# A change to a kernel

A Trainium2 kernel in raw Bass. Each change is traced through the code before it is run; then its result is given, and at the end why.

## The inputs

From the reference program:

~~~python
kernel_name = 'mk_xattn_ffn_d1_seqx_r2_4f4bd9'
~~~

The reference program's inputs, by name, type and shape:

~~~text
x: float32 [8, 512, 2048]
ctx_4096: float32 [8, 512, 2048]
L0_ffn_A_w: float32 [512, 2048]
L0_ffn_B_w: float32 [2048, 512]
L0_ffn_Wq_w: float32 [16, 2048]
L0_ffn_keys: float32 [64, 16]
~~~

## The kernel

This version passes the check below. Parts that the changes do not touch are left out, as marked.

~~~python
from contextlib import ExitStack
import numpy as np
import concourse.bass as bass
from concourse import mybir
F32 = mybir.dt.float32
F32R = mybir.dt.float32r
ALU = mybir.AluOpType
ACT = mybir.ActivationFunctionType
B, L, D = 8, 512, 2048
P = 128
CH = 512
GPB = D // CH
GROUPS = B * GPB
LT = L // P
CT = CH // P
# ... lines 16 to 22 left out
KD = D // P
KN = NFFN // P
PARTS = 8
RING = 4
ROWS = np.concatenate([np.arange(P), 511 - np.arange(P), 255 - np.arange(P), 256 + np.arange(P)])
LAST_ROW = P
def transform_tables():
    H = L // 2
    p = np.arange(P)
    cos, sin, pi = np.cos, np.sin, np.pi
    def alt(n):
        return 1.0 - 2.0 * (n % 2)
    cyc = [2 * p, 2 * p + 1]
    neg = [8 * p + 1, 8 * p + 5]
    fwd = []
    for par in range(2):
        th = 2 * pi * np.outer(p + 0.5, cyc[par]) / L
# ... lines 40 to 46 left out
    for par in range(2):
        near = 2 * pi * np.outer(p + 0.5, neg[par]) / (2 * L)
        far = 2 * pi * np.outer(255 - p + 0.5, neg[par]) / (2 * L)
# ... lines 50 to 52 left out
    ones = -np.stack([sin(2 * pi * np.outer(t, neg[par]) / (2 * L)).sum(0) for par in range(2)], 1)
    evens, odds = [], []
    for par in range(2):
        even = 2.0 * cos(2 * pi * np.outer(cyc[par], np.arange(P + 1)) / L) / L
        odd = -2.0 * sin(2 * pi * np.outer(cyc[par], np.arange(P + 1)) / L) / L
        odd[:, 0] = 0.0
        if par == 0:
            even[0] = alt(np.arange(P + 1)) / L
            odd[0] = 0.0
            even -= even[:, P:]
# ... lines 63 to 93 stand in the diff
    neg_cos, neg_sin = ([both(fn, neg[par], 2 * L) for par in range(2)] for fn in (cos, sin))
    for half, n in enumerate((p, 255 - p)):
        cyc_cos[0][half][0] /= 2
        cyc_sin[0][half][0] = alt(n) / (2 * L)
    back = []
    for sign, tabs in ((1, (neg_sin[0], neg_sin[1], cyc_cos[0])), (-1, (neg_cos[0], neg_cos[1], cyc_sin[0])),
                       (-1, (neg_sin[0], neg_sin[1], cyc_cos[1])), (1, (neg_cos[0], neg_cos[1], cyc_sin[1]))):
        back += [(near + sign * far) / 2 for near, far in tabs]
# ... lines 102 to 107 left out
def build_program(nc, x, ctx, a_w, b_w, wq_w, keys, tables, out):
    with ExitStack() as st:
        place = [st]
        def sb(name, shape, dt=F32):
            return place[0].enter_context(nc.sbuf_tensor(name, shape, dt))
# ... lines 113 to 117 left out
        def sem(name):
            return st.enter_context(nc.semaphore(name))
        ident, pace = sb("ident", [P, P]), sb("pace", [P, 32])
        sum_x, square_x = sb("sum_x", [P, LT, GPB]), sb("square_x", [P, LT, GPB])
        total_x, near_mean = sb("total_x", [P, 3, LT]), sb("near_mean", [P, LT])
        bn_x, norm_x = sb("bn_x", [P, LT, GPB, 6]), [sb(f"norm_x{n}", [P, LT, 2]) for n in range(2)]
        rstd2, shift2 = sb("rstd2", [P, TT]), sb("shift2", [P, TT])
        early = ExitStack()
        place[0] = early
        xfs, v_cyc, v_neg = [None, None], [None, None], [None, None]
# ... lines 128 to 140 stand in the diff
        ones, rstd, shift = sb("ones", [P, 2]), sb("rstd", [P, LT]), sb("shift", [P, LT])
        consts = sb("consts", [P, 1 + 2 * LT])
        top, exp_top = sb("top", [P, CT, 16]), sb("exp_top", [P, CT, TOPK])
        neg_max, exp_sum, inv_sum = sb("neg_max", [P, CT]), sb("exp_sum", [P, CT]), sb("inv_sum", [P, CT])
        evac_ps = [ps(f"evac{s}", [P, CH]) for s in range(2)]
        lag_ps = ps("lag", [P, 2, L])
        pair_ps = ps("pair", [P, 4, CH])
# ... lines 148 to 168 left out
        start_loaded = [sem(f"start_loaded{n}") for n in range(GPB)]
        tables_loaded, fwd_loaded, tables_split, x0_half = (
            sem("tables_loaded"), sem("fwd_loaded"), sem("tables_split"), sem("x0_half"))
        stat_loaded, stat_used = sem("stat_loaded"), sem("stat_used")
        stat_summed, near_done, var_step = sem("stat_summed"), sem("near_done"), sem("var_step")
        norm_step, root_done, norm_ready = sem("norm_step"), sem("root_done"), sem("norm_ready")
        consts_set, squares_summed = sem("consts_set"), sem("squares_summed")
        x_loaded = [sem(f"x_loaded{n}") for n in range(2)]
# ... lines 177 to 183 stand in the diff
        lag_ready, cos_copied, lag_folded, low_copied, corr_summed = (
            sem("lag_ready"), sem("cos_copied"), sem("lag_folded"), sem("low_copied"), sem("corr_summed"))
        topk_step, exp_done, inv_done, picked = sem("topk_step"), sem("exp_done"), sem("inv_done"), sem("picked")
        first_put, cyc_summed, odd_summed = sem("first_put"), sem("cyc_summed"), sem("odd_summed")
        weighted, w_folded, first_folded = sem("weighted"), sem("w_folded"), sem("first_folded")
        even_copied, att_done, stored = sem("even_copied"), sem("att_done"), sem("stored")
        rows_loaded = [[sem(f"rows_loaded{n}_{h}") for h in range(2)] for n in range(RING)]
        small_loaded, xin_loaded, out_stored = sem("small_loaded"), sem("xin_loaded"), sem("out_stored")
        cin_loaded, c_added = sem("cin_loaded"), sem("c_added")
        part_loaded = [sem(f"part_loaded{n}") for n in range(PARTS)]
        part_hi, part_lo = sem("part_hi"), sem("part_lo")
# ... lines 195 to 205 left out
        ctx_t = ctx.rearrange("b (j p) d -> b p j d", p=P)
# ... lines 207 to 212 left out
        def quarter(r, off):
            return (3 + r + off) % GPB, (3 + r + off) // GPB
        def at_group(arr, k, r, off):
            q, later = quarter(r, off)
# ... lines 217 to 222 stand in the diff
            return isinstance(i, int) and i == n
        def evac_cyc(i, n):
            return n if is_step(i, 0) else 12 * i - 4 + n
        def evac_neg(i, n):
            return 4 + n if is_step(i, 0) else 12 * i + n
# ... lines 228 to 251 left out
        W_BLOCKS = (2, 3, 0, 1)
        W_FOLDS = 14
        SPLITS = 2
        def folded_of(g, t):
            return first_folded if g == GROUPS - 1 and t < 2 else w_folded
# ... lines 257 to 266 left out
        HALVES = (slice(0, D // 2), slice(D // 2, D))
# ... lines 268 to 291 left out
        def _(sp):
            def load_x(k, r, off):
# ... lines 294 to 299 stand in the diff
                sp.dma_start(v_last[:], row.broadcast_to((P, CH))).then_inc(last_loaded, 16)
            def load_stat(k, r, dst, signal):
                sp.dma_start(dst, x_t[bass.ds(k + 2, 1), :, :, r * CH:(r + 1) * CH]
                             .rearrange("o p j c -> (o p) j c")).then_inc(signal, 16)
            for q, buf in enumerate((e[:], pick[:], p_f[:], r_f[:, 4:8, :])):
                load_stat(-2, q, buf, start_loaded[q])
                if q == 1:
                    load_v(-1, 1, 0)
            sp.dma_start(fwd[:].rearrange("p n m -> p (n m)"), tables["fwd"]).then_inc(fwd_loaded, 16)
            sp.dma_start(ones[:], tables["ones"]).then_inc(fwd_loaded, 16)
            load_last(-1, 1, 0)
            load_stat(-1, 0, stat_in[:], stat_loaded)
# ... lines 312 to 318 stand in the diff
                if is_step(i, 0):
                    sp.wait_ge(stat_used, LT * 2)
                    load_stat(-1, 1, stat_in[:], stat_loaded)
                if i + 2 < GROUPS:
# ... lines 323 to 334 stand in the diff
                        if b:
                            sp.wait_ge(odd_summed, 16 * i)
# ... lines 337 to 342 left out
                if b:
                    sp.wait_ge(att_done, i)
                    sp.dma_start(at_group(att_t, k, r, -1), att_sb[:]).then_inc(stored, 16)
            def load_part(n):
                sp.dma_start(part_of(n, a_in, b_in), a_w[n] if n < 4 else b_w[n - 4]).then_inc(part_loaded[n], 16)
            def load_rows(k, j, h):
                slot = j % RING
# ... lines 350 to 362 left out
            def last_group(i):
                sp.wait_ge(stored, 16 * GPB)
                sp.wait_ge(pair_ready, pair_x(i - 1, 1) + 1)
                sp.wait_ge(stat_used, LT * (1 + GPB * (B - 1)))
                for h in range(2):
                    load_rows(0, 0, h)
                load_others(0, 0, 0)
                sp.wait_ge(v_ready, i + 1)
                for h in range(2):
                    load_rows(0, 1, h)
                sp.wait_ge(pair_ready, pair_x(i, 1) + 1)
                load_part(0)
                sp.wait_ge(evac_dve, 2 * i + 2)
# ... lines 376 to 379 left out
                sp.wait_ge(prod_ready, prod_w(i, 3) + 1)
# ... lines 381 to 422 left out
        def _(pe):
# ... lines 424 to 427 left out
            def turn_tile(t, q):
# ... lines 429 to 440 left out
                for m in range(4):
                    last = nc.tensor.transpose(tp_ps[bank_of(t, q)][:, m, :], xn[:, (4 * q + m) * P:(4 * q + m + 1) * P], ident[:])
                last.then_inc(tp_ready, 1)
            def queries(t, q):
# ... lines 445 to 451 left out
                for j in range(4):
                    last = nc.tensor.matmul(sc_ps[32 * j:32 * j + 32, 0:P], wq[:, 4 * q + j, :], xt_full[:, q % 2, j, :],
# ... lines 454 to 456 left out
            def body(k, r, a, b, f, s):
# ... lines 458 to 468 left out
                def x_spectrum(n):
# ... lines 470 to 478 left out
                    for part, (t, fold) in enumerate(((4, 0), (1, 3)) if n == 0 else ((2, 2), (3, 1))):
                        last = nc.tensor.matmul(pair_ps[:, 2 * n + part, :], fwd[:, t, :], xfs[i % 2][:, fold, :], start=True, stop=True)
                    last.then_inc(pair_ready, 1)
                def ctx_negacyclic(blocks):
                    for n in blocks:
                        if n < 3:
                            pe.wait_ge(evac_act, 6 * i + 3 + n)
                        else:
                            pe.wait_ge(evac_dve, 2 * i + 1)
                        t = 5 + 4 * (n // 2) + 2 * (n % 2)
                        first, second = (3, 1) if n % 2 == 0 else (0, 2)
                        nc.tensor.matmul(evac_ps[n % 2][:], fwd[:, t, :], v[:, first, :], start=True, stop=False)
                        nc.tensor.matmul(evac_ps[n % 2][:], fwd[:, t + 1, :], v[:, second, :], start=False, stop=True).then_inc(evac_ready, 1)
                def turn_last():
                    pe.wait_ge(first_folded, W_FOLDS // 2)
                    for l in (0, 3, 1, 2):
# ... lines 495 to 505 stand in the diff
                        pe.wait_ge(tables_loaded, 16 * 4)
                    if is_step(i, GROUPS):
                        turn_last()
                        return
                    pe.wait_ge(w_folded, W_FOLDS * i)
                    for l in range(LT):
                        if l == 0 and a:
                            pe.wait_ge(evac_act, 6 * i + 6)
                        elif l == 1 and a:
                            pe.wait_ge(prod_ready, prod_x(i, 1) + 1)
                        elif l == 1:
                            pe.wait_ge(att_done, i - 1)
# ... lines 518 to 524 stand in the diff
                    return nc.tensor.matmul(lag_ps[:, t % 2, cols], p_f[:, row, t * P:(t + 1) * P], lags[:, cols],
                                            start=True, stop=True)
                def first_corr():
                    if is_step(i, 0):
                        pe.wait_ge(tables_loaded, 16 * 4)
                    pe.wait_ge(add_done, add_x(i, 0) + 1)
                    pe.wait_ge(dc_ready, i + 1)
                    for t in (0, 1):
                        if not is_step(i, 0):
                            pe.wait_ge(picked, CT * (i - 1) + 3 + t)
# ... lines 535 to 546 left out
                def weights_spectrum(n):
                    blk = W_BLOCKS[n]
                    if n >= 2:
                        pe.wait_ge(prod_ready, prod_w(i, n - 2) + 1)
                    elif a:
                        pe.wait_ge(prod_ready, prod_x(i, n) + 1)
                    elif n == 0:
                        pe.wait_ge(even_copied, i - 1)
                    else:
# ... lines 556 to 569 stand in the diff
                    return nc.tensor.matmul(pair_ps[:, bank, :], back[:, 3 * bank + n, :], r_f[:, row, :], start=n == 0, stop=n == 2)
                if is_step(i, 1):
# ... lines 572 to 575 left out
                elif a:
# ... lines 577 to 622 left out
            def tile_step(u, k, r, a, b, f):
# ... lines 624 to 629 left out
                if b:
# ... lines 631 to 633 left out
                    for m in range(KN):
                        last = nc.tensor.transpose(zt_ps[:, m, :], zg[:, m * P:(m + 1) * P], ident[:])
                    last.then_inc(zt_ready, 1)
                if a:
                    pe.wait_ge(tp_hi, tp_at(u, 3) + 1)
                    pe.wait_ge(tp_lo, tp_at(u, 3) + 1)
                    for kt in range(KD):
# ... lines 641 to 645 left out
                        last = split_mm(z_ps[:], xt[:, 0, kt, :], xt[:, 1, kt, :], a_hi[:, kt, :], a_lo[:, kt, :],
# ... lines 647 to 650 left out
                def out_bank(q):
# ... lines 652 to 656 left out
                    for m in range(KN):
                        last = split_mm(out_ps[q % 2][:], zt_hi[:, m, :], zt_lo[:, m, :],
# ... lines 659 to 678 left out
        def _(dve):
# ... lines 680 to 697 left out
            def first_normalizers():
                mv, y = norm_x
                near, root = y[:, :, 0], y[:, :, 1]
# ... lines 701 to 737 left out
            def tile_low(t, q):
                dve.wait_ge(tp_hi, tp_at(t, q) + 1)
                part = slice(4 * q, 4 * q + 4)
# ... lines 741 to 751 left out
            def tile_normalizer(t):
# ... lines 753 to 756 left out
                nc.vector.tensor_tensor(root2, root2, near2, ALU.mult).then_inc(stat2_step, 1)
                dve.wait_ge(stat2_step, 9 * t + 8)
                nc.vector.scalar_tensor_tensor(root2, root2, -0.5, near2, ALU.mult, ALU.mult).then_inc(stat2_step, 1)
                dve.wait_ge(stat2_step, 9 * t + 9)
                nc.vector.scalar_tensor_tensor(rstd2[:, col], root2, 1.5, near2, ALU.add, ALU.mult).then_inc(norm2_ready, 1)
                dve.wait_ge(norm2_ready, 2 * t + 1)
                nc.vector.scalar_tensor_tensor(shift2[:, col], mean2[:, 0:1], -1.0, rstd2[:, col],
                                               ALU.mult, ALU.mult).then_inc(norm2_ready, 1)
# ... lines 765 to 784 stand in the diff
                    dve.wait_ge(prod_ready, prod_x(i, 0) + 1)
                    dc = v_cyc[cur][0:1, 0, :]
                    nc.vector.tensor_tensor(dc, dc, lag_ps[0:1, 0, :], ALU.add).then_inc(dc_ready, 1)
                def sums_of(pair):
                    t = pair[0]
                    both = slice(t, t + 2)
                    cos_in = e[:, both, 0:2 * P].rearrange("p t (s n) -> p t s n", n=P)[:, :, :, 1:]
# ... lines 792 to 848 left out
                    statistics(stat_in, 0, 0)
                if a:
# ... lines 851 to 861 stand in the diff
                        hold(stat_used, LT * (1 + GPB))
                        dve.wait_ge(norm_ready, NORM_OPS)
# ... lines 864 to 873 left out
                if b:
                    for l in range(LT):
                        dve.wait_ge(w_hi_done, LT * (i - 1) + l + 1)
                        nc.vector.tensor_tensor(w_lo[:, l, :], turned(l), w_hi[:, l, :].bitcast(F32),
                                                ALU.subtract).then_inc(w_lo_done, 1)
# ... lines 879 to 883 left out
                if b:
                    for n in range(4):
# ... lines 886 to 901 stand in the diff
                            sums_of((0, 1))
# ... lines 903 to 1019 left out
        def _(act):
            def norm(k, r, off, tiles, src=None):
                for j in tiles:
                    t = slice(j, j + 1)
                    part = xfs[(3 + r + off) % 2][:, j, :]
# ... lines 1025 to 1066 left out
            def norm_tile(t, slot):
                act.wait_ge(norm2_ready, 2 * t + 2)
                col = bass.ds(t, 1)
                nc.scalar.activation(xn[:], rows[slot][:], ACT.Identity, bias=shift2[:, col],
                                     scale=rstd2[:, col]).then_inc(xn_ready, 1)
# ... lines 1072 to 1076 left out
            def body(k, r, a, b, f, s):
                i = 4 * k + 3 + r
                cur, before = (r + 1) % 2, r % 2
# ... lines 1080 to 1090 stand in the diff
                    act.wait_ge(pair_ready, pair_out(i, 0) + 1)
                    if not is_step(i, 1):
                        act.wait_ge(stored, 16 * (i - 1))
                    nc.scalar.activation(att_sb[:, 2:4, :], pair_ps[:, 0:2, :], ACT.Copy).then_inc(even_copied, 1)
                def weigh(g, t):
# ... lines 1096 to 1105 stand in the diff
                    act.wait_ge(lag_ready, CT * i + t + 2)
                    nc.scalar.activation(e[:, both, 0:2 * P], lag_ps[:, :, 0:2 * P], ACT.Copy).then_inc(cos_copied, 1)
                    act.wait_ge(lag_folded, corr_at(i, t, 1))
                    nc.scalar.activation(e[:, both, 2 * P:L].rearrange("p t (h n) -> p t h n", n=P),
                                         lag_ps[:].rearrange("p t (h s n) -> p t h s n", s=2, n=P)[:, :, :, 1, :],
                                         ACT.Copy).then_inc(low_copied, 1)
# ... lines 1112 to 1118 left out
                if a:
                    if b and not is_step(i, 1):
                        act.wait_ge(prod_ready, prod_w(i - 1, 3) + 1)
                    for part in range(2):
                        evac_from(part, evac_cyc(i, part), v_cyc[cur][:, part, :])
# ... lines 1124 to 1127 left out
                        top_exp(i - 1, t)
                if b and a and not is_step(i, 1):
# ... lines 1130 to 1138 stand in the diff
                if is_step(i, 0):
                    norm(k, r, 1, range(LT), pick)
# ... lines 1141 to 1147 stand in the diff
                    act.wait_ge(last_loaded, 16 * (i + 1))
# ... lines 1149 to 1157 stand in the diff
                        nc.scalar.activation(w_hi[:, l, :], turned(l), ACT.Copy).then_inc(w_hi_done, 1)
                if a:
# ... lines 1160 to 1163 left out
                    norm_inputs(k, r, 2)
                    norm(k, r, 2, range(LT))
# ... lines 1166 to 1172 stand in the diff
                    row_squares(i + 2)
                elif b and i + 1 < GROUPS:
# ... lines 1175 to 1178 left out
                if is_step(i, GROUPS):
                    tile_root(0)
                    act.wait_ge(prod_ready, prod_w(i - 1, 3) + 1)
                    part_high(0)
                    part_high(1)
                    act.wait_ge(lag_ready, CT * GROUPS)
                    part_high(2)
                    act.wait_ge(prod_ready, prod_w(i, 1) + 1)
                    norm_tile(0, 0)
                    act.wait_ge(first_folded, W_FOLDS // 2)
                    act.wait_ge(w_folded, W_FOLDS * GROUPS - W_FOLDS // 2)
# ... lines 1190 to 1195 stand in the diff
                    for t in (0, 1):
                        top_exp(i, t)
# ... lines 1198 to 1204 stand in the diff
                    for t in (2, 3):
                        top_exp(i, t)
# ... lines 1207 to 1213 stand in the diff
                    for q in range(3):
                        tile_high(0, q)
# ... lines 1216 to 1265 left out
        @block.gpsimd
        def _(pool):
# ... lines 1268 to 1277 stand in the diff
                xf = xfs[g % 2]
# ... lines 1279 to 1313 stand in the diff
                done = 3 * (m - 2)
                pool.wait_ge(norm_step, NORM_STEPS * m + 1)
                nc.gpsimd.tensor_tensor(off, mean, near_mean[:], ALU.add).then_inc(var_step, 1)
                pool.wait_ge(squares_summed, m - 1)
                pool.wait_ge(var_step, done + 1)
                nc.gpsimd.tensor_tensor(squares, squares, consts[:, 1 + LT:1 + 2 * LT], ALU.mult).then_inc(var_step, 1)
                nc.gpsimd.tensor_tensor(off_square, off, off, ALU.mult).then_inc(var_step, 1)
                pool.wait_ge(var_step, done + 3)
                nc.gpsimd.tensor_tensor(var, squares, off_square, ALU.subtract).then_inc(norm_step, LT - 1)
            def normalizers(m):
                mv, y = norm_x
                near, root = y[:, :, 0], y[:, :, 1]
# ... lines 1326 to 1336 left out
            def add_half(t, k, j, h):
                slot = j % RING
                half = rows[slot][:, HALVES[h]]
                first, second, op = (half, cin[:], ALU.add if slot in (0, 3) else ALU.subtract)
                if slot == 1:
                    first, second = second, first
# ... lines 1343 to 1352 left out
            first = prod[:, 2:4, :, :].rearrange("p n s c -> p (n s) c")
            nc.gpsimd.tensor_tensor(first[:, 0:2, :], vf[:, 0:4:2, :], vf[:, 1:4:2, :], ALU.add)
            nc.gpsimd.tensor_tensor(first[:, 2:4, :], vf[:, 0:4:2, :], vf[:, 1:4:2, :], ALU.subtract).then_inc(v_half, 1)
            pool.wait_ge(v_half, 1)
            nc.gpsimd.tensor_tensor(vf[:, 0:2, :], first[:, 0:4:2, :], first[:, 1:4:2, :], ALU.add)
            nc.gpsimd.tensor_tensor(vf[:, 2:4, :], first[:, 0:4:2, :], first[:, 1:4:2, :], ALU.subtract).then_inc(v_ready, 1)
            second = r_f[:, 4:8, :]
            pool.wait_ge(x_ready, 1)
            pool.wait_ge(v1_loaded, 16)
            nc.gpsimd.tensor_tensor(second[:, 0:2, :], att_sb[:, 0:4:2, :], att_sb[:, 1:4:2, :], ALU.add)
            nc.gpsimd.tensor_tensor(second[:, 2:4, :], att_sb[:, 0:4:2, :], att_sb[:, 1:4:2, :], ALU.subtract).then_inc(v_half, 1)
# ... lines 1364 to 1378 stand in the diff
                    for n in range(2):
                        add_products(prod_x(i, n), n, p_f[:, 2 * n:2 * n + 2, :])
                if is_step(i, 0):
                    begin_fold_x(1)
                    end_fold_x(1)
                    pool.wait_ge(v_half, 2)
                    nc.gpsimd.tensor_tensor(att_sb[:, 0:2, :], second[:, 0:4:2, :], second[:, 1:4:2, :], ALU.add)
# ... lines 1386 to 1396 stand in the diff
                        add_products(prod_w(i, n), n, r_f[:, 2 * blk:2 * blk + 2, :])
                        if n == 0 and s and r == 3:
                            pool.wait_ge(normed, LT * (i + 2))
                            normalizers(k + 2)
# ... lines 1401 to 1419 stand in the diff
            def tile_step(u, k, r, a, b, f):
                if later_tile(u):
# ... lines 1422 to 1425 left out
def laid_out(name, a):
# ... lines 1427 to 1432 left out
    if name == "L0_ffn_Wq_w":
        wide = np.zeros((P, KD, 32), a.dtype)
# ... lines 1435 to 1439 left out
def kernel(**inputs):
# ... lines 1441 to 1446 left out
    for name in _INS:
        a = _np.ascontiguousarray(laid_out(name, _np.asarray(inputs[name])))
        arrays[f"in_{name}_dram"] = a
        args.append(nc.dram_tensor(f"in_{name}_dram", a.shape, _mybir.dt.from_np(a.dtype), kind="ExternalInput").ap())
# ... lines 1451 to 1457 left out
~~~

## The check

Each version is built for the chip and then run in the instruction-level simulator with its race detector on. The run must end, and the outputs must be finite and agree with the reference within bounds. A version can fail by a data race, a semaphore race, a deadlock, NaN or inf, wrong values, a read of memory that it has not written, or a refusal by the build. The simulator fills memory that was never written with NaN and refuses most reads of bytes that still belong to an earlier tile.

## Change 1, to the kernel above

~~~diff
--- before.py
+++ after.py
@@ -63,31 +63,28 @@
         evens.append(even)
         odds.append(odd)
     lags = [evens[0][:, :P], evens[1][:, :P], odds[1], odds[0][:, 1:P]]
-    near = [p, np.where(p == 0, P, H - p)]
     wts = []
     for par in range(2):
-        for fn in (cos, sin):
-            for half in range(2):
-                f = cyc[par].copy()
-                if par == 0:
-                    f[0] = H
-                m = fn(2 * pi * np.outer(near[half], f) / L)
-                if fn is cos:
-                    m -= 1.0
-                    if half == 0:
-                        m[0] = alt(f) - 1.0
-                elif half == 0:
-                    m[0] = 0.0
-                if par == 0 and fn is sin:
-                    m[:, 0] = 0.0
-                wts.append(m)
+        f = cyc[par].copy()
+        if par == 0:
+            f[0] = H
+        th = 2 * pi * np.outer(p, f) / L
+        c, s = cos(th), sin(th)
+        if par == 0:
+            c -= 1.0
+            c[0] = cos(pi * f / 2) - 1.0
+            s[0] = 0.0
+            s[:, 0] = 0.0
+        else:
+            s[0] = sin(pi * f / 2)
+        wts += [c, s]
     for par in range(2):
-        for fn in (cos, sin):
-            for half in range(2):
-                m = fn(2 * pi * np.outer(near[half], neg[par]) / (2 * L))
-                if half == 0 and fn is sin:
-                    m[0] = sin(pi * neg[par] / 2)
-                wts.append(m)
+        th = 2 * pi * np.outer(p, neg[par]) / (2 * L)
+        c, s = cos(th), sin(th)
+        rest_sum, rest_off, sum_sum, sum_off = (c + s) / 2, (c - s) / 2, (s + c) / 2 - 0.5, (s - c) / 2
+        rest_sum[0], rest_off[0] = cos(pi * neg[par] / 4), 1.0
+        sum_sum[0], sum_off[0] = sin(pi * neg[par] / 4) - 0.5, -0.5
+        wts += [rest_sum, rest_off, sum_sum, sum_off]
     def both(fn, f, length):
         return [2.0 * fn(2 * pi * np.outer(f, n + 0.5) / length) / (2 * L) for n in (p, 255 - p)]
     cyc_cos, cyc_sin = ([both(fn, cyc[par], L) for par in range(2)] for fn in (cos, sin))
@@ -128,13 +125,14 @@
         xfs[0], half_fold, stat_in = sb("xf0", [P, 4, CH]), sb("half_fold", [P, 4, CH]), sb("stat_in", [P, LT, CH])
         xfs[1], vf = sb("xf1", [P, 4, CH]), sb("vf", [P, 4, CH])
         fwd, v_last = sb("fwd", [P, 13, P]), sb("v_last", [P, CH])
-        v_cyc[0], v_neg[0] = sb("v_cyc0", [P, 6, CH]), sb("v_neg0", [P, 6, CH])
+        v_cyc[0], v_neg[0], ctx_sum = sb("v_cyc0", [P, 4, CH]), sb("v_neg0", [P, 4, CH]), sb("ctx_sum", [P, 4, CH])
         p_f, lags = sb("p_f", [P, 4, CH]), sb("lags", [P, L])
         sb("apart", [P, CH])
         e, pick = sb("e", [P, CT, L]), sb("pick", [P, CT, L])
-        v_neg[1], v_cyc[1] = sb("v_neg1", [P, 6, CH]), sb("v_cyc1", [P, 6, CH])
+        ctx_add, v_neg[1], v_cyc[1] = sb("ctx_add", [P, 4, CH]), sb("v_neg1", [P, 4, CH]), sb("v_cyc1", [P, 4, CH])
         w_hi, w_lo = sb("w_hi", [P, LT, CH], F32R), sb("w_lo", [P, LT, CH], F32R)
-        wts_hi, wts_lo = sb("wts_hi", [P, 16, P], F32R), sb("wts_lo", [P, 16, P], F32R)
+        wts_hi, wts_lo = sb("wts_hi", [P, 12, P], F32R), sb("wts_lo", [P, 12, P], F32R)
+        sb("apart2", [P, 8, P])
         prod = sb("prod", [P, 4, 2, CH])
         r_f, back = sb("r_f", [P, 8, CH]), sb("back", [P, 12, P])
         att_sb = sb("att_sb", [P, 4, CH])
@@ -177,7 +175,9 @@
         v_loaded, last_loaded, normed = sem("v_loaded"), sem("last_loaded"), sem("normed")
         v1_loaded = sem("v1_loaded")
         x_half, x_ready, v_half, v_ready = sem("x_half"), sem("x_ready"), sem("v_half"), sem("v_ready")
-        evac_ready, evac_act, evac_dve, minus_done = sem("evac_ready"), sem("evac_act"), sem("evac_dve"), sem("minus_done")
+        evac_ready, evac_act, evac_dve = sem("evac_ready"), sem("evac_act"), sem("evac_dve")
+        near_loaded, far_loaded, far_negated, ctx_summed = (
+            sem("near_loaded"), sem("far_loaded"), sem("far_negated"), sem("ctx_summed"))
         dc_scaled, dc_ready, dc_put = sem("dc_scaled"), sem("dc_ready"), sem("dc_put")
         w_hi_done, w_lo_done = sem("w_hi_done"), sem("w_lo_done")
         pair_ready, prod_ready, add_done = sem("pair_ready"), sem("prod_ready"), sem("add_done")
@@ -217,6 +217,12 @@
             return arr[bass.ds(k + later, 1), :, :, q * CH:(q + 1) * CH].rearrange("o p j c -> (o p) j c")
         def turned(l):
             return (evac_ps[0][:], pair_ps[:, 2, :], pair_ps[:, 3, :], evac_ps[1][:])[l]
+        SUM, OFF, REST_SUM, REST_OFF = range(4)
+        W_TERMS = (((0, SUM),), ((1, REST_OFF),)), (((2, OFF),), ((3, REST_SUM),)), \
+            (((4, REST_SUM), (5, REST_OFF)), ((6, SUM), (7, OFF))), (((8, REST_SUM), (9, REST_OFF)), ((10, SUM), (11, OFF)))
+        def lags_of(l, t):
+            src, start = ((pick, 0), (e, 2 * P), (pick, 2 * P), (e, 0))[l]
+            return src[:, t, start:start + P]
         def left_in(t):
             return evac_ps[t][:] if t < 2 else lag_ps[:, t - 2, :]
         def is_step(i, n):
@@ -294,6 +300,12 @@
                 sp.dma_start(xfs[(3 + r + off) % 2][:], at_group(x_t, k, r, off)).then_inc(x_loaded[(3 + r + off) % 2], 16)
             def load_v(k, r, off):
                 sp.dma_start(vf[:], at_group(ctx_t, k, r, off)).then_inc(v_loaded, 16)
+            def load_far(k, r, off):
+                sp.dma_start(ctx_add[:, 0:2, :], at_group(ctx_t, k, r, off)[:, 1:4:2, :]).then_inc(far_loaded, 16)
+            def load_near(k, r, off):
+                rows_of = at_group(ctx_t, k, r, off)[:, 0:4:2, :]
+                sp.dma_start(ctx_sum[:, 0:2, :], rows_of).then_inc(near_loaded, 16)
+                sp.dma_start(ctx_sum[:, 2:4, :], rows_of).then_inc(near_loaded, 16)
             def load_last(k, r, off):
                 q, later = quarter(r, off)
                 row = ctx[bass.ds(k + later, 1), LAST_ROW:LAST_ROW + 1, q * CH:(q + 1) * CH].rearrange("o p c -> (o p) c")
@@ -312,7 +324,7 @@
             sp.dma_start(att_sb[:], at_group(ctx_t, -1, 1, 1)).then_inc(v1_loaded, 16)
             sp.dma_start(lags[:], tables["lags"]).then_inc(tables_loaded, 16)
             sp.dma_start(ident[:], tables["ident"]).then_inc(tables_loaded, 16)
-            sp.dma_start(r_f[:, 0:4, :].rearrange("p n c -> p (n c)"), tables["wts"]).then_inc(tables_loaded, 16)
+            sp.dma_start(r_f[:, 0:3, :].rearrange("p n c -> p (n c)"), tables["wts"]).then_inc(tables_loaded, 16)
             sp.dma_start(back[:].rearrange("p n m -> p (n m)"), tables["back"]).then_inc(tables_loaded, 16)
             def body(k, r, a, b, f, s):
                 i = 4 * k + 3 + r
@@ -323,12 +335,18 @@
                     sp.wait_ge(pair_ready, pair_x(i, 1) + 1)
                     load_x(k, r, 2)
                 if f:
-                    if not is_step(i, 1):
+                    if is_step(i, 0):
                         sp.wait_ge(evac_ready, evac_neg(i, 3) + 1)
-                        load_v(k, r, 2 if is_step(i, 0) else 1)
+                        load_far(k, r, 2)
+                        load_near(k, r, 2)
                     sp.wait_ge(dc_scaled, i + 1)
                     sp.wait_ge(evac_dve, 2 * i + 2)
                     load_last(k, r, 1)
+                if i >= 1 and i + 2 < GROUPS:
+                    sp.wait_ge(ctx_summed, 16 * i)
+                    load_far(k, r, 2)
+                    sp.wait_ge(v_ready, i + 2)
+                    load_near(k, r, 2)
                 for g in (2,) if is_step(i, 0) else (3, 4) if is_step(i, 1) else (i + 3,):
                     if g < GPB * (B - 1):
                         sp.wait_ge(stat_used, LT * (g + 1))
@@ -495,11 +513,11 @@
                         if l == 1:
                             pe.wait_ge(att_done, i - 1)
                         for t in (0, 1):
-                            nc.tensor.transpose(turned(l)[:, t * P:(t + 1) * P], pick[:, t, l * P:(l + 1) * P], ident[:])
+                            nc.tensor.transpose(turned(l)[:, t * P:(t + 1) * P], lags_of(l, t), ident[:])
                     pe.wait_ge(w_folded, W_FOLDS * GROUPS - W_FOLDS // 2)
                     for l in range(LT):
                         for t in (2, 3):
-                            last = nc.tensor.transpose(turned(l)[:, t * P:(t + 1) * P], pick[:, t, l * P:(l + 1) * P], ident[:])
+                            last = nc.tensor.transpose(turned(l)[:, t * P:(t + 1) * P], lags_of(l, t), ident[:])
                         last.then_inc(evac_ready, 1)
                 def turn_weights():
                     if is_step(i, 1):
@@ -518,7 +536,7 @@
                         elif l == 3 and a:
                             pe.wait_ge(evac_dve, 2 * i + 2)
                         for t in range(CT):
-                            last = nc.tensor.transpose(turned(l)[:, t * P:(t + 1) * P], pick[:, t, l * P:(l + 1) * P], ident[:])
+                            last = nc.tensor.transpose(turned(l)[:, t * P:(t + 1) * P], lags_of(l, t), ident[:])
                         last.then_inc(evac_ready, 1)
                 def lag_share(t, row):
                     cols = (slice(0, P), slice(3 * P + 1, L), slice(P, 2 * P), slice(2 * P, 3 * P + 1))[row]
@@ -556,14 +574,13 @@
                         pe.wait_ge(att_done, i - 1)
                     if is_step(i, 1) and n == 0:
                         pe.wait_ge(tables_split, SPLITS)
-                    cos_in, sin_in = (0, 2) if blk < 2 else (2, 0)
-                    for part, first in sorted(enumerate((cos_in, sin_in)), key=lambda pf: pf[1]):
+                    for part in (1, 0):
+                        terms = W_TERMS[blk][part]
                         if n == 0:
-                            pe.wait_ge(w_lo_done, LT * (i - 1) + first + 2)
-                        for h in range(2):
-                            t = 4 * blk + 2 * part + h
+                            pe.wait_ge(w_lo_done, LT * (i - 1) + terms[-1][1] + 1)
+                        for t, l in terms:
                             last = split_mm(pair_ps[:, 2 * (n % 2) + part, :], wts_hi[:, t, :], wts_lo[:, t, :],
-                                            w_hi[:, first + h, :], w_lo[:, first + h, :], h == 0, h == 1)
+                                            w_hi[:, l, :], w_lo[:, l, :], t == terms[0][0], t == terms[-1][0])
                     last.then_inc(pair_ready, 1)
                 def out_row(bank, n):
                     row = ((5, 7, 0), (4, 6, 1), (5, 7, 2), (4, 6, 3))[bank][n]
@@ -765,20 +782,32 @@
             def body(k, r, a, b, f, s):
                 i = 4 * k + 3 + r
                 cur, before = (r + 1) % 2, r % 2
-                def products(first, pair, second, vs, plus_one):
-                    c_ps, s_ps = (pair_ps[:, 2 * pair + part, :].unsqueeze(1).broadcast_to((P, 2, CH)) for part in range(2))
-                    if plus_one:
-                        nc.vector.scalar_tensor_tensor(first, c_ps, 1.0, vs[:, 0:2, :], ALU.add, ALU.mult).then_inc(first_put, 1)
+                def of_pair(pair, part, wide=2):
+                    bank = pair_ps[:, 2 * pair + part, :]
+                    return bank.unsqueeze(1).broadcast_to((P, 2, CH)) if wide == 2 else bank
+                def products_x(n):
+                    cos_v, turned_v = v_cyc[cur][:, 2 * n:2 * n + 2, :], v_cyc[cur][:, 2 * n:2 * n + 2, :][:, ::-1, :]
+                    nc.vector.tensor_tensor(p_f[:, 2 * n:2 * n + 2, :], of_pair(n, 0), cos_v, ALU.mult)
+                    nc.vector.tensor_tensor(prod[:, n, :, :], of_pair(n, 1), turned_v, ALU.mult).then_inc(prod_ready, 1)
+                def products_neg(n, blk):
+                    v = v_neg[before][:, 2 * (blk % 2):2 * (blk % 2) + 2, :]
+                    nc.vector.tensor_tensor(r_f[:, 2 * blk:2 * blk + 2, :], of_pair(n % 2, 0), v, ALU.mult)
+                    nc.vector.scalar_tensor_tensor(prod[:, n, :, :], of_pair(n % 2, 1), 0.5, v[:, ::-1, :], ALU.add, ALU.mult).then_inc(prod_ready, 1)
+                def products_cyc(n, blk):
+                    v = v_cyc[before][:, 2 * blk:2 * blk + 2, :]
+                    if blk == 0:
+                        nc.vector.scalar_tensor_tensor(r_f[:, 0:2, :], of_pair(n % 2, 0), 1.0, v, ALU.add, ALU.mult).then_inc(first_put, 1)
                     else:
-                        nc.vector.tensor_tensor(first, c_ps, vs[:, 0:2, :], ALU.mult)
-                    nc.vector.tensor_tensor(second, s_ps, vs[:, 1:3, :], ALU.mult).then_inc(prod_ready, 1)
+                        nc.vector.tensor_tensor(r_f[:, 2 * blk:2 * blk + 2, :], of_pair(n % 2, 0), v, ALU.mult)
+                    nc.vector.tensor_tensor(prod[:, n, 0, :], of_pair(n % 2, 1, 1), v[:, 1, :], ALU.mult)
+                    nc.vector.scalar_tensor_tensor(prod[:, n, 1, :], of_pair(n % 2, 1, 1), -1.0, v[:, 0, :], ALU.mult, ALU.mult).then_inc(prod_ready, 1)
                 def evac_sin(n, i=i, cur=cur):
                     dve.wait_ge(evac_ready, evac_neg(i, 2 * n + 1) + 1)
                     if n == 0:
                         if is_step(i, 0):
                             dve.wait_ge(fwd_loaded, 32)
                         dve.wait_ge(last_loaded, 16 * (i + 1))
-                    nc.vector.scalar_tensor_tensor(v_neg[cur][:, 3 * n + 1, :], v_last[:], ones[:, n:n + 1], evac_ps[1][:],
+                    nc.vector.scalar_tensor_tensor(v_neg[cur][:, 2 * n + 1, :], v_last[:], ones[:, n:n + 1], evac_ps[1][:],
                                                    ALU.mult, ALU.add).then_inc(evac_dve, 1)
                 def add_constant():
                     dve.wait_ge(dc_scaled, i + 1)
@@ -851,11 +880,10 @@
                     for n in range(2):
                         dve.wait_ge(pair_ready, pair_x(i, n) + 1)
                         dve.wait_ge(evac_act, 6 * i + 2 * n + 2)
-                        dve.wait_ge(minus_done, 4 * i + n + 1)
                         if not is_step(i, 0):
                             dve.wait_ge(lag_ready, CT * i)
                             dve.wait_ge(add_done, (add_x(0, n) if is_step(i, 1) else add_w(i - 1, n)) + 1)
-                        products(p_f[:, 2 * n:2 * n + 2, :], n, prod[:, n, :, :], v_cyc[cur][:, 3 * n:3 * n + 3, :], False)
+                        products_x(n)
                         if n == 0 and not (is_step(i, 0) or is_step(i, 1)):
                             evac_sin(0)
                     if s and r == 3 and k + 2 == 1:
@@ -886,16 +914,16 @@
                         blk = W_BLOCKS[n]
                         dve.wait_ge(pair_ready, pair_w(i, n) + 1)
                         if n == 0:
-                            dve.wait_ge(minus_done, 4 * i)
                             dve.wait_ge(evac_act, 6 * i)
                             dve.wait_ge(evac_dve, 2 * i)
                             dve.wait_ge(dc_ready, i)
-                        vs = (v_cyc if blk < 2 else v_neg)[before][:, 3 * (blk % 2):3 * (blk % 2) + 3, :]
                         if n == 0 and not is_step(i, 1):
                             dve.wait_ge(pair_ready, pair_out(i - 1, 1) + 1)
                         if n < 2:
                             dve.wait_ge(add_done, (add_x(i, n) if a else add_w(i - 1, n)) + 1)
-                        products(r_f[:, 2 * blk:2 * blk + 2, :], n % 2, prod[:, n, :, :], vs, blk < 2)
+                            products_neg(n, blk)
+                        else:
+                            products_cyc(n, blk)
                         if n == 0 and s and r == 3:
                             invert(k + 2)
                         if is_step(i, 1) and n == 1:
@@ -1080,11 +1108,8 @@
                 def evac_from(bank, n, dst):
                     act.wait_ge(evac_ready, n + 1)
                     nc.scalar.activation(dst, evac_ps[bank][:], ACT.Copy).then_inc(evac_act, 1)
-                def minus(dst, src, n):
-                    act.wait_ge(evac_act, n)
-                    nc.scalar.activation(dst, src, ACT.Copy, scale=-1.0).then_inc(minus_done, 1)
                 def put_constant():
-                    act.wait_ge(first_put, 2 * i - 1)
+                    act.wait_ge(first_put, i)
                     act.wait_ge(dc_ready, i)
                     nc.scalar.activation(r_f[0:1, 0, :], v_cyc[before][0:1, 0, :], ACT.Copy).then_inc(dc_put, 1)
                 def copy_even():
@@ -1096,10 +1121,6 @@
                     act.wait_ge(inv_done, pair_at(g, t))
                     act.wait_ge(picked, CT * g + t + 1)
                     nc.scalar.activation(e[:, t, :], e[:, t, :], ACT.Copy, scale=inv_sum[:, t:t + 1]).then_inc(weighted, 1)
-                def middle_copy(g, t):
-                    both = slice(t, t + 2)
-                    act.wait_ge(weighted, CT * g + t + 2)
-                    nc.scalar.activation(pick[:, both, 0:L:2 * P], e[:, both, 2 * P::-2 * P], ACT.Copy).then_inc(folded_of(g, t), 1)
                 def lag_copies(pair):
                     t = pair[0]
                     both = slice(t, t + 2)
@@ -1130,9 +1151,7 @@
                     last_exponentials()
                 if a:
                     for part in range(2):
-                        evac_from(part, evac_cyc(i, 2 + part), v_cyc[cur][:, 3 + part, :])
-                    for n in range(2):
-                        minus(v_cyc[cur][:, 3 * n + 2, :], v_cyc[cur][:, 3 * n, :], 6 * i + 2 * n + 1)
+                        evac_from(part, evac_cyc(i, 2 + part), v_cyc[cur][:, 2 + part, :])
                 if is_step(i, 1):
                     last_exponentials()
                     evac_from(0, evac_neg(i, 0), v_neg[cur][:, 0, :])
@@ -1141,7 +1160,6 @@
                 if b and a:
                     for t in (2, 3):
                         weigh(i - 1, t)
-                    middle_copy(i - 1, 2)
                 if a:
                     if not is_step(i, 1):
                         evac_from(0, evac_neg(i, 0), v_neg[cur][:, 0, :])
@@ -1149,9 +1167,7 @@
                     if not is_step(i, 0):
                         act.wait_ge(picked, CT * (i - 1) + 3)
                     nc.scalar.activation(lag_ps[0:1, 0, :], v_last[0:1, :], ACT.Copy, scale=float(L)).then_inc(dc_scaled, 1)
-                    minus(v_neg[cur][:, 2, :], v_neg[cur][:, 0, :], 6 * i + 5)
-                    evac_from(0, evac_neg(i, 2), v_neg[cur][:, 3, :])
-                    minus(v_neg[cur][:, 5, :], v_neg[cur][:, 3, :], 6 * i + 6)
+                    evac_from(0, evac_neg(i, 2), v_neg[cur][:, 2, :])
                 if b:
                     for l in range(LT):
                         act.wait_ge(evac_ready, evac_wt(i, l) + 1)
@@ -1166,7 +1182,7 @@
                 if is_step(i, 0):
                     act.wait_ge(tables_loaded, 16 * 4)
                     nc.scalar.activation(wts_hi[:].rearrange("p n m -> p (n m)"),
-                                         r_f[:, 0:4, :].rearrange("p n c -> p (n c)"), ACT.Copy).then_inc(tables_split, 1)
+                                         r_f[:, 0:3, :].rearrange("p n c -> p (n c)"), ACT.Copy).then_inc(tables_split, 1)
                 if i > 1 and i + 2 < GPB * (B - 1):
                     row_sums(i + 2)
                     put_constant()
@@ -1190,6 +1206,9 @@
                     part_high(3)
                 if b and i + 1 >= GROUPS:
                     put_constant()
+                if i + 2 < GROUPS:
+                    act.wait_ge(far_loaded, 16 * (i + 1))
+                    nc.scalar.activation(ctx_add[:, 2:4, :], ctx_add[:, 0:2, :], ACT.Copy, scale=-1.0).then_inc(far_negated, 1)
                 if a:
                     for t in (0, 1):
                         big_exp(i, t)
@@ -1198,7 +1217,6 @@
                     lag_copies((2, 3))
                     for t in (0, 1):
                         weigh(i, t)
-                    middle_copy(i, 0)
                 if is_step(i, GROUPS - 1):
                     for t in (2, 3):
                         big_exp(i, t)
@@ -1207,7 +1225,6 @@
                     copy_even()
                     for t in (2, 3):
                         weigh(i, t)
-                    middle_copy(i, 2)
                 if is_step(i, GROUPS):
                     act.wait_ge(prod_ready, prod_w(i, 3) + 1)
                     act.wait_ge(dc_put, i)
@@ -1268,10 +1285,7 @@
             def begin_fold_x(g):
                 xf = xfs[g % 2]
                 pool.wait_ge(normed, LT * g + LT)
-                if isinstance(g, int) and g < 3:
-                    pool.wait_ge(x_ready, g)
-                else:
-                    pool.wait_ge(v_ready, g)
+                pool.wait_ge(x_ready, g)
                 nc.gpsimd.tensor_tensor(half_fold[:, 0:2, :], xf[:, 0:4:2, :], xf[:, 1:4:2, :], ALU.add)
                 nc.gpsimd.tensor_tensor(half_fold[:, 2:4, :], xf[:, 0:4:2, :], xf[:, 1:4:2, :], ALU.subtract).then_inc(x_half, 1)
             def end_fold_x(g):
@@ -1279,35 +1293,43 @@
                 pool.wait_ge(x_half, g + 1)
                 nc.gpsimd.tensor_tensor(xf[:, 0:2, :], half_fold[:, 0:4:2, :], half_fold[:, 1:4:2, :], ALU.add)
                 nc.gpsimd.tensor_tensor(xf[:, 2:4, :], half_fold[:, 0:4:2, :], half_fold[:, 1:4:2, :], ALU.subtract).then_inc(x_ready, 1)
-            def begin_fold_v(g):
-                pool.wait_ge(v_loaded, 16 * g)
-                pool.wait_ge(x_ready, g + 1)
-                nc.gpsimd.tensor_tensor(half_fold[:, 0:2, :], vf[:, 0:4:2, :], vf[:, 1:4:2, :], ALU.add)
+            def sum_ctx(g):
+                pool.wait_ge(near_loaded, 32 * (g - 1))
+                pool.wait_ge(far_negated, g - 1)
+                nc.gpsimd.dma_start(ctx_sum[:], ctx_add[:], accum_op=ALU.add).then_inc(ctx_summed, 16)
             def middle_fold_v(g):
-                nc.gpsimd.tensor_tensor(half_fold[:, 2:4, :], vf[:, 0:4:2, :], vf[:, 1:4:2, :], ALU.subtract).then_inc(v_half, 1)
+                pool.wait_ge(ctx_summed, 16 * (g - 1))
+                pool.wait_ge(evac_ready, evac_neg(0 if is_step(g, 2) else g - 1, 3) + 1)
+                nc.gpsimd.tensor_tensor(vf[:, 0:2, :], ctx_sum[:, 0:4:2, :], ctx_sum[:, 1:4:2, :], ALU.add)
             def end_fold_v(g):
-                pool.wait_ge(v_half, g + 1)
-                nc.gpsimd.tensor_tensor(vf[:, 0:2, :], half_fold[:, 0:4:2, :], half_fold[:, 1:4:2, :], ALU.add)
-                nc.gpsimd.tensor_tensor(vf[:, 2:4, :], half_fold[:, 0:4:2, :], half_fold[:, 1:4:2, :], ALU.subtract).then_inc(v_ready, 1)
+                nc.gpsimd.tensor_tensor(vf[:, 2:4, :], ctx_sum[:, 0:4:2, :], ctx_sum[:, 1:4:2, :], ALU.subtract).then_inc(v_ready, 1)
             def add_products(idx, slot, dst):
                 pool.wait_ge(prod_ready, idx + 1)
-                nc.gpsimd.tensor_tensor(dst, dst, prod[:, slot, :, :], ALU.add).then_inc(add_done, 1)
+                nc.gpsimd.tensor_tensor(dst[:, 0, :], dst[:, 0, :], prod[:, slot, 0, :], ALU.add)
+                nc.gpsimd.tensor_tensor(dst[:, 1, :], dst[:, 1, :], prod[:, slot, 1, :], ALU.subtract).then_inc(add_done, 1)
             def send_products(i, n, signal):
                 blk = W_BLOCKS[n]
                 pool.wait_ge(prod_ready, prod_w(i, n) + 1)
                 nc.gpsimd.dma_start(r_f[:, 2 * blk:2 * blk + 2, :], prod[:, n, :, :], accum_op=ALU.add).then_inc(signal, 16)
             def fold_w(g, t):
-                pool.wait_ge(weighted, CT * g + t + 1)
-                lag = e[:, t, :].rearrange("p (s h n) -> p s h n", h=2, n=P)
-                up, down = lag[:, :, 0, 1:], lag[:, :, 1, 1:]
-                sums, rests = (pick[:, t, h * 2 * P:(h + 1) * 2 * P].rearrange("p (s n) -> p s n", n=P)[:, :, 1:] for h in range(2))
-                nc.gpsimd.tensor_tensor(sums, up, down, ALU.add).then_inc(folded_of(g, t), 1)
-                nc.gpsimd.tensor_tensor(rests, up, down, ALU.subtract).then_inc(folded_of(g, t), 1)
-                if t % 2 == 1:
-                    both = slice(t - 1, t + 1)
-                    up, down = e[:, both, P:P + 1], e[:, both, 3 * P:3 * P + 1]
-                    nc.gpsimd.tensor_tensor(pick[:, both, P:P + 1], up, down, ALU.add).then_inc(folded_of(g, t), 1)
-                    nc.gpsimd.tensor_tensor(pick[:, both, 3 * P:3 * P + 1], up, down, ALU.subtract).then_inc(folded_of(g, t), 1)
+                both, folded = slice(t, t + 2), folded_of(g, t)
+                done = 0 if g == GROUPS - 1 and t == 0 else W_FOLDS * g + (W_FOLDS // 2 if t and g < GROUPS - 1 else 0)
+                pool.wait_ge(weighted, CT * g + t + 2)
+                lag = e[:, both, :].rearrange("p t (s h n) -> p t s h n", h=2, n=P)
+                up, down = lag[:, :, :, 0, 1:], lag[:, :, :, 1, 1:]
+                sums, rests = (pick[:, both, h * 2 * P:(h + 1) * 2 * P].rearrange("p t (s n) -> p t s n", n=P)[:, :, :, 1:] for h in range(2))
+                nc.gpsimd.tensor_tensor(sums, up, down, ALU.add).then_inc(folded, 1)
+                nc.gpsimd.tensor_tensor(rests, up, down, ALU.subtract).then_inc(folded, 1)
+                first, middle, third = (e[:, both, n * P:n * P + 1] for n in (1, 2, 3))
+                nc.gpsimd.tensor_tensor(pick[:, both, 0:1], first, third, ALU.add).then_inc(folded, 1)
+                nc.gpsimd.tensor_tensor(pick[:, both, 2 * P:2 * P + 1], first, third, ALU.subtract).then_inc(folded, 1)
+                nc.gpsimd.tensor_tensor(middle, e[:, both, 0:1], middle, ALU.subtract).then_inc(folded, 1)
+                pool.wait_ge(folded, done + 2)
+                halves = pick[:, both, :].rearrange("p t (h s n) -> p t h s n", s=2, n=P)
+                near, far = halves[:, :, :, 0, 1:], halves[:, :, :, 1, 1:]
+                offs = e[:, both, :].rearrange("p t (s m) -> p t s m", s=2)[:, :, ::-1, 1:P]
+                nc.gpsimd.tensor_tensor(offs, near, far, ALU.subtract).then_inc(folded, 1)
+                nc.gpsimd.tensor_tensor(near, near, far, ALU.add).then_inc(folded, 1)
             def variance(m):
                 mean, var = norm_x[0][:, :, 0], norm_x[0][:, :, 1]
                 squares, off, off_square = (total_x[:, n, :] for n in range(3))
@@ -1364,15 +1386,14 @@
             def body(k, r, a, b, f, s):
                 i = 4 * k + 3 + r
                 if b:
-                    for t in (0, 1):
-                        fold_w(i - 1, t)
+                    fold_w(i - 1, 0)
                 if f and b:
                     begin_fold_x(i + 1)
+                    sum_ctx(i + 1)
                 if s and r == 3 and k + 2 > 1:
                     variance(k + 2)
                 if b:
-                    for t in (2, 3):
-                        fold_w(i - 1, t)
+                    fold_w(i - 1, 2)
                 if is_step(i, GROUPS):
                     add_half(1, 0, 1, 0)
                 if a:
@@ -1386,11 +1407,8 @@
                     nc.gpsimd.tensor_tensor(att_sb[:, 2:4, :], second[:, 0:4:2, :], second[:, 1:4:2, :], ALU.subtract).then_inc(v_ready, 1)
                 if is_step(i, GROUPS - 1):
                     add_half(0, 0, 0, 0)
-                if f:
-                    if b:
-                        end_fold_x(i + 1)
-                    if not is_step(i, 0):
-                        begin_fold_v(i + 1)
+                if f and not is_step(i, 0):
+                    middle_fold_v(i + 1)
                 if b:
                     for n in range(2):
                         blk = W_BLOCKS[n]
@@ -1401,19 +1419,19 @@
                     pool.wait_ge(dc_put, i)
                     send_products(i, 2, cyc_summed)
                 if f and not is_step(i, 0):
-                    middle_fold_v(i + 1)
+                    end_fold_v(i + 1)
                 if b:
                     send_products(i, 3, odd_summed)
                 if is_step(i, GROUPS - 1):
                     add_half(0, 0, 0, 1)
                 if is_step(i, GROUPS):
                     add_half(1, 0, 1, 1)
-                if f and not is_step(i, 0):
-                    end_fold_v(i + 1)
+                if f and b:
+                    end_fold_x(i + 1)
                 if is_step(i, 0):
                     pool.wait_ge(tables_split, 1)
                     nc.gpsimd.tensor_tensor(wts_lo[:].rearrange("p n m -> p (n m)"),
-                                            r_f[:, 0:4, :].rearrange("p n c -> p (n c)"),
+                                            r_f[:, 0:3, :].rearrange("p n c -> p (n c)"),
                                             wts_hi[:].rearrange("p n m -> p (n m)").bitcast(F32),
                                             ALU.subtract).then_inc(tables_split, 1)
             steps(body)
~~~

### Trace

1. Hunks in order.
 - Tables: 16 weight tables become 12.
 - SBUF: `v_cyc`/`v_neg` go from six to four blocks, `ctx_sum` and `ctx_add` fill the gap, and `apart2` pads the shorter `wts_hi`/`wts_lo`.
 - Semaphores: `minus_done` goes; `near_loaded`, `far_loaded`, `far_negated`, `ctx_summed` come.
 - Helpers: `W_TERMS` and `lags_of` are new.
 - SP: `load_far` and `load_near` replace most `load_v`; `wts` fills `r_f[:, 0:3]`.
 - PE: transposes read `lags_of(l, t)`; weight spectra follow `W_TERMS`.
 - DVE: three product functions replace `products`.
 - ACT: `minus` and `middle_copy` go; the far rows are negated.
 - Pool: `sum_ctx`, a new `fold_w` over tile pairs, `add_products` split in add and subtract, `begin_fold_x` waits only on `x_ready`, and `end_fold_x(i + 1)` moves to after `end_fold_v(i + 1)`.

2. Space. Before, `v_cyc0 + v_neg0` held 12 blocks of 512; now 4+4+4 = 12. The other side is 4+4+4 = 12 as well. Each weight tile loses 4·P elements, two tiles lose 8·P, and `apart2` is `[P, 8, P]`. The total and later addresses stay. 12·128 = 1536 = 3·512, so `r_f[:, 0:3, :]` matches the tables.

3. Does the context sum count correctly? At i = 0, SP issues far (16) and two near loads (32). ACT at i = 0 waits `far_loaded` 16 and gives `far_negated` 1. At i = 1, `sum_ctx(2)` waits `near_loaded` 32 and `far_negated` 1, and its accumulating DMA gives `ctx_summed` 16. SP at i = 1 waits `ctx_summed` 16 before overwriting `ctx_add`, and `v_ready` 3 before overwriting `ctx_sum`; `end_fold_v(2)` makes the third `v_ready`, after groups 0 and 1. At i = 29, far load number 30 fetches group 31; at i = 30, `sum_ctx(31)` waits 32·30 and 30. Both near loads of a round must land to reach the full multiple of 32, and the next round waits behind `v_ready`. ACT's rewrite of `ctx_add[:, 2:4]` follows `far_loaded`, whose load followed `ctx_summed`. The Trainium skill (DMA page) makes the full completion count the ordering for an accumulating DMA, and that count is what is awaited here.

4. Can `vf` be overwritten early? `middle_fold_v(g)` waits `evac_neg(g - 1, 3) + 1`, the last negacyclic matmul of the earlier group; for g = 2 it uses group 0, since group 1 was folded in `att_sb`. This closes `vf`. The old SP load waited for the same event, so the wait adds no cycle at that point in the pool's order.

5. `fold_w` counts: sums, rests, two edge columns, middle, offs, near = 7 per pair, 14 per group, equal to `W_FOLDS`. For g = 31: t = 0 counts on `first_folded` from 0, t = 2 on `w_folded` from 14·31 = 434; PE waits 7 and 448 − 7 = 441. For g = 5, t = 2, `done` = 70 + 7 = 77 and the wait is 79. Both wide reads of `e` precede the offs write, through `pool.wait_ge(folded, done + 2)`. Column 0 of `lags_of(1)` is `e[2P]`, written as e0 − e2P; column 0 of `lags_of(3)` is the untouched e0. Every column is written.

6. Do PE's new reads of `e` meet the next `lag_copies`? ACT copies after `lag_ready` of the new group. PE matmuls complete in program order, so this closes if `turn_weights` precedes the correlations in the PE body. Those calling lines are left out; the old folds of `e` needed the same order for their `w_folded` wait to protect them.

7. Products. `first_put` is now raised only for blk 0, once per body, so `act.wait_ge(first_put, i)` fits. `products_neg` goes with n = 0, 1 (blocks 2, 3) and `products_cyc` with n = 2, 3. `prod[:, n, 1]` takes −1 in the cyclic case because the DMA can only add; the pool path subtracts instead. Each vector instruction has at most one PSUM tensor input. `minus_done` has no remaining wait in the printed lines.

8. Now the moved `end_fold_x`. It reads `half_fold` in both of its instructions and then raises `x_ready`. Formerly the pool order in a body was `end_fold_x`, `begin_fold_v`, `middle_fold_v`, `end_fold_v`, with the v fold also passing through `half_fold`; so `v_ready` g + 1 came after the last read of `half_fold`. Which waits lean on that? In `begin_fold_x` the wait changed to `x_ready`. SP's tail was not changed:
 `sp.wait_ge(v_ready, i + 1)` then `load_rows(0, 1, h)`.

9. Which buffer is row slot 1? The placement lines are left out. The early tiles begin `xf0`, `half_fold`, `stat_in`, each `[P, 4, CH]`, the size of a `D` row. In `last_group`, slot 0 waits for `pair_x(i - 1, 1)`, the last reader of `xfs[0]` (group 30); `load_others` waits `stat_used`, which fits `stat_in`; slot 1 between them waits `v_ready` 32. `vf` cannot be it, since PE still reads `vf` after that event. `half_fold`, whose last reader had been `end_fold_v(31)`, fits.

10. Run i = 30 on the pool. `begin_fold_x(31)` writes `half_fold`; `middle_fold_v(31)`; two products; `send_products(30, 2)`; `end_fold_v(31)` raises `v_ready` to 32; `send_products(30, 3)`; only then `end_fold_x(31)` reads `half_fold`. SP in `last_group(31)` sees `v_ready` 32 and writes slot 1.

11. Does another wait bring SP behind `end_fold_x(31)`? SP's body 30 waits `odd_summed` and `att_done` 30; these follow `send_products(30, 3)`, still ahead of `end_fold_x`. `stored`, `pair_x(30, 1)` and `stat_used` are older. The wait that would imply `x_ready` 32, `pair_ready, pair_x(i, 1) + 1`, stands after the slot 1 loads. Completion of the products DMA says nothing about the later pool instructions. The hidden lines of `load_rows` could hold a wait, but none is printed. Nothing shown orders the read and the write.

12. Weighing: the counts, layout and arithmetic hold where printed. The fault met is the row load into the bytes of `half_fold` against the pool's `end_fold_x(31)`, ordered before through `v_ready`. If the two really overlap, group 31's values would also be spoiled, but the race detector would report first. The alias is inferred from the waits, so some doubt stays. The forecast is a data race.

Verdict before the run: it fails with a data race (chance of passing: 24 in 100).

### Result

The version failed with a data race.

~~~text
RaceCondition: Single-core race (core 0)
WRITE(rows1) without proper synchronization with prior op READ(half_fold) which is Pool instruction #1014, but this WRITE is only synchronized with Pool instructions through #1011. The current op is SDMA packets on HWDGE queue of SP (qSPDynamicHW) engines 0,1,2,3,4,5,6,7,8,9,10,11,12,13,14,15 (#226 on engine 0).
Prior Instruction I-17163 :  PL TensorTensor out=[dt.float32@xf1_set+1024:[[2048, 128], [1, 1024]]] in=[dt.float32@half_fold_set:[[2048, 128], [1024, 2], [1, 512]], dt.float32@half_fold_set+512:[[2048, 128], [1024, 2], [1, 512]]] op=AluOpType.subtract  update:S[x_ready]++1
Current Instruction I-515 :  SP DMACopy wait:S[v_ready]>=32 out=[dt.float32@rows1_set:[[2048, 128], [1, 1024]]] in=[dt.float32@out_0_dram_set+262144:[[2048, 128], [1, 1024]]] queue=qSPDynamicHW mode=Copy oob_is_err=True cce_op=AluOpType.bypass single_packet=False ant_dge_precooked=True  update:S[rows_loaded1_0]+=16
~~~

## Trying a fix

Steps 8 to 11 found this. The write to `rows1`, SP's I-515 with only `v_ready` >= 32, meets Pool #1014, the subtract of `end_fold_x(31)` that reads `half_fold` and raises `x_ready`; the wait covers Pool only through #1011. The moved call needs `x_ready` 32 there.

~~~diff
--- before.py
+++ after.py
@@ -386,5 +386,5 @@
                     load_rows(0, 0, h)
                 load_others(0, 0, 0)
-                sp.wait_ge(v_ready, i + 1)
+                sp.wait_ge(x_ready, i + 1)
                 for h in range(2):
                     load_rows(0, 1, h)
~~~

In `last_group` i is 31, and `end_fold_x(31)` makes the 32nd `x_ready` after its last read of `half_fold`, behind `end_fold_v(31)` on the pool. No deadlock is added: the following `pair_x(i, 1)` wait already needs that fold. `begin_fold_x` already counts `x_ready`. The remaining risk is a hidden second race, such as a left-out later load over `e`, which PE now also reads, or over the rearranged context blocks. A pass is more likely than not. Chance of passing: 77 in 100.

The patched version passed the check.

The run confirms that ordering the slot 1 loads behind the 32nd `x_ready` ends the race and causes no deadlock; the patched version was not run on a chip. It cures the fault and gives up the overlap of those loads with `end_fold_x(31)`. The forecast's claim that the `pair_x(i, 1)` wait already needs that fold rests on left-out PE lines.

## Why change 1 failed

The rule is that a DMA write must be ordered, directly or through other waits, behind the completion of an engine's earlier read of the same bytes. Before the change, `end_fold_v` itself read `half_fold` after `end_fold_x`, so its `v_ready` covered every read. The Trainium skill's overview calls unsynchronised access to the same memory a real hazard, so a chip could load rows over unread fold data and spoil group 31. How often they would overlap there is not run.

The trace in hindsight. Steps 8 to 11 decided it: the moved reader, the unchanged `v_ready` wait and the order at i = 30 hold.

Step 11 is false in "SP's body 30 waits `odd_summed`": that wait stands inside `if g < GPB * (B - 1)`, and at i = 30 g is 33 against 28, so it is skipped. Of the two, only `att_done` 30 is waited there, and its producer is left out; the finding stands. Step 1 overstates in "`begin_fold_x` waits only on `x_ready`": it still waits on `normed` first, and only the `v_ready` branch went; the verdict does not rest on it.

Step 9 inferred the alias from sizes and waits, and the message settles it. Step 11's doubt about the hidden lines of `load_rows` is settled: no wait there helped. Step 6 rested on left-out calling lines, so the printed code does not show that order; the checker raised no objection to it in the patched version.

To carry over. When a reader of a shared buffer is moved behind the instruction whose semaphore announced its end, list every wait on that semaphore, including one in a tail loop that reuses the bytes under another name.
